# A change to a kernel

A Trainium2 kernel in raw Bass. Each change is traced through the code before it is run; then its result is given, and at the end why.

## The inputs

From the reference program:

~~~python
kernel_name = 'mk_xattn_ffn_d1_seqx_r4_cef4a8'
~~~

The reference program's inputs, by name, type and shape:

~~~text
x: float32 [16, 256, 512]
ctx_2048: float32 [16, 256, 512]
L0_xattn_Wq: float32 [256, 256]
L0_xattn_bq: float32 [256]
L0_xattn_Wk: float32 [256, 256]
L0_xattn_bk: float32 [256]
L0_xattn_Wv: float32 [256, 256]
L0_xattn_bv: float32 [256]
L0_xattn_Wo: float32 [256, 256]
L0_xattn_bo: float32 [256]
L0_ffn_A: float32 [8, 64, 512]
L0_ffn_B: float32 [8, 512, 64]
L0_ffn_Wr: float32 [8, 512]
L0_ffn_br: float32 [8]
~~~

## The kernel

This version passes the check below. Parts that the changes do not touch are left out, as marked.

~~~python
from contextlib import ExitStack
import concourse.bass as bass
from concourse import mybir
F32 = mybir.dt.float32
F32R = mybir.dt.float32r
ALU = mybir.AluOpType
ACT = mybir.ActivationFunctionType
X_AXIS = mybir.AxisListType.X
P = 128
BATCHES, C, T = 16, 256, 512
HEADS, KC = 16, 16
SCALE = float(KC) ** -0.5
E, R, D = 8, 64, 512
EPS = 1e-5
CH = C // P
DCH = D // P
QUADS = HEADS // 4
PIECES = T // P
STEPS = QUADS * PIECES
LAG = STEPS // 2
UNITS = 4 * STEPS
SPLIT_ROWS = 96
FULL_ROWS = SPLIT_ROWS + 2
NORM = 14
QUAD_NORM = [0, 3, 7, 10]
ROUTE = 10
BLOCKS = T // 32
V_ROW = 3 * (KC + 1) + 32
BANK_TURNS = [
    ("hidden1", "y0", "q0", "q1", "k1", "logits"),
    ("hidden_turn0", "hidden_turn1", "max0", "v0", "out0", "max2", "v1", "hidden0"),
    ("max3", "y1", "k0", "max1", "out1", "x_turn0", "x_turn1", "logit_turn"),
]
FIRST_TILE_OUT = [(1, 1), (2, 0), (2, 1), (2, 3), (3, 0), (3, 1)]
SECOND_TILE_OUT = [(3, 3), (4, 0), (4, 1), (4, 3), (5, 0), (5, 1)]
Q0, K0, V0 = [(5, 3), (6, 0), (6, 1)], [(6, 3), (7, 0), (7, 1)], [(7, 3), (8, 0), (8, 1)]
Q1, K1, V1 = [(8, 3), (9, 0), (9, 1)], [(11, 3), (12, 0), (12, 1)], [(13, 0), (13, 1)]
TURN_MAX = [(5, 0), (9, 0), (12, 0)]
OUT0, OUT1 = [(9, 3), (10, 0), (10, 1)], [(10, 3), (11, 0), (11, 1)]
FIRST_FULL, LAST_FULL = 3, BATCHES - 3
class Iteration:
    def __init__(self, b, looped=False):
        self.b, self.looped = b, looped
    def live(self, offset):
        return self.looped or 0 <= self.b + offset < BATCHES
def counts(n):
    return not isinstance(n, int) or n > 0
def stand_alone(eng, sem):
    eng.sem_inc(sem, 1)
def run_iterations(eng, body):
    for b in range(-1, FIRST_FULL):
        body(Iteration(b))
    with eng.Fori(FIRST_FULL, LAST_FULL + 1) as b:
        body(Iteration(b, looped=True))
    for b in range(LAST_FULL + 1, BATCHES + 2):
        body(Iteration(b))
def xattn_experts(nc, x, ctx_in, wq_t, wk_t, wv_t, wo_t, bq, bk, bv, bo, a_t, b_t, wr_t, br, out):
    with ExitStack() as stack:
        def sb(name, shape, dt=F32):
            return stack.enter_context(nc.sbuf_tensor(name, shape, dt))
        def bank(name):
            return stack.enter_context(nc.psum_tensor(name, [P, 512], F32))
        def sem(name):
            return stack.enter_context(nc.semaphore(name))
        def split(name, shape):
            return sb(f"{name}_hi", shape, F32R), sb(f"{name}_lo", shape, F32R)
        wq_parts = split("wq", [P, CH, C])
        wk_parts = split("wk", [P, CH, C])
        wv_parts = split("wv", [P, CH, C])
        wo_parts = split("wo", [P, CH, C])
        bq_sb = sb("bq_sb", [P, CH])
        bk_sb = sb("bk_sb", [P, CH])
        bv_sb = sb("bv_sb", [P, C])
        bo_sb = sb("bo_sb", [P, CH])
        a_parts = split("a", [P, DCH, E * R])
        b_parts = split("b", [P, DCH, D])
        wr_parts = split("wr", [P, DCH, E])
        br_sb = sb("br_sb", [E, 1])
        ident = sb("ident", [P, P])
        rank = sb("rank", [P, CH, E])
        minus_half = sb("minus_half", [P, CH])
        ctx_raw = sb("ctx_raw", [P, CH, T])
        ctx_parts = split("ctx", [P, CH, T])
        xn = sb("xn", [P, CH, T])
        xn_parts = split("xn", [P, CH, T])
        q_hi = sb("q_hi", [P, CH, T], F32R)
        q_lo = sb("q_lo", [P, CH, T], F32R)
        k_hi = sb("k_hi", [P, CH, T], F32R)
        k_lo = sb("k_lo", [P, CH, T], F32R)
        q_stack = sb("q_stack", [P, HEADS, T], F32R)
        k_stack = sb("k_stack", [P, HEADS, T], F32R)
        neg_max = sb("neg_max", [P, QUADS, 4, PIECES])
        max_rows = sb("max_rows", [4 * PIECES, 2, P], F32R)
        probs = sb("probs", [P, 2, 4, T])
        v_plain = sb("v_plain", [P, PIECES, C])
        v_ones = sb("v_ones", [P, QUADS, PIECES, V_ROW])
        turned = sb("turned", [P, BLOCKS, 32])
        inv_sum = sb("inv_sum", [P, BLOCKS, 1])
        normed = sb("normed", [P, BLOCKS, 32])
        heads_out = sb("heads_out", [P, T])
# ... lines 101 to 190 left out
        def heads_part(part, c):
            return xn_parts[part][:, 1, :] if c else heads0_parts[part][:, :]
        def quad_v(q):
            return v_ones[:, q, :, 0:4 * (KC + 1)].rearrange("p s (i k) -> p s i k", k=KC + 1)
# ... lines 195 to 211 left out
        def _(sp):
            def load_x(b):
                sp.dma_start(xn[:, :, :], x_view[b, :, :, :]).then_inc(x_in, 16)
            def load_ctx(b):
                sp.dma_start(ctx_raw[:, :, :], ctx_view[b, :, :, :]).then_inc(ctx_in_sem, 16)
            def stack_quad(b, q):
# ... lines 218 to 220 left out
                if counts(b * UNITS + (16 * q + 16 - UNITS)):
                    sp.wait_ge(s2_ready, b * UNITS + (16 * q + 16 - UNITS))
                else:
                    if q == 0:
                        sp.wait_ge(first_zeros_set, 2)
# ... lines 226 to 232 left out
            def stack_max(b, q):
                sp.wait_ge(max_lo_done, b * 4 + (q + 1))
                for n in range(2):
                    row = SPLIT_ROWS + n
                    to = q_stack[row:row + 1, 4 * q:4 * q + 4, :].rearrange("o h (s t) -> o (h s) t", t=P)
                    sp.dma_start(to.bitcast(F32), max_rows[:, n, :].bitcast(F32)).then_inc(max_rows_in[q], 16)
            def store(b, t):
                sp.wait_ge(y_done, b * 2 + (t + 1))
                stand_alone(sp, passed)
                sp.dma_start(out_view[b, :, t, :], y_out[:, t, :]).then_inc(out_stored[t], 16)
# ... lines 243 to 284 left out
        def _(pool):
# ... lines 286 to 298 left out
            def set_zeros(to, q):
                nc.gpsimd.memset(to[0:SPLIT_ROWS, 4 * q:4 * q + 4, :].bitcast(F32), 0.0).then_inc(pads_set, 1)
            def set_ones(q):
                nc.gpsimd.memset(k_stack[SPLIT_ROWS:FULL_ROWS, 4 * q:4 * q + 4, :].bitcast(F32),
                                 1.0).then_inc(pads_set, 1)
            def set_pads(q):
                n = (0, 2, 4, 7)[q]
                set_zeros(q_stack, q)
                pool.wait_ge(pads_set, n + 1)
                set_zeros(k_stack, q)
                pool.wait_ge(pads_set, n + 2)
                if q > 1:
                    set_ones(q)
                    pool.wait_ge(pads_set, n + 3)
# ... lines 313 to 315 left out
            def bias_v(b, q):
                pool.wait_ge(v_plain_done, b * 2 + 2)
                if counts(b * STEPS + (4 * q + 4 - STEPS)):
                    pool.wait_ge(pv_done, b * STEPS + (4 * q + 4 - STEPS))
                stand_alone(pool, passed)
                bias = bv_sb[:, 64 * q:64 * q + 64].rearrange("p (i k) -> p i k", k=KC)
                nc.gpsimd.tensor_tensor(
                    quad_v(q)[:, :, :, 0:KC], v_plain[:, :, 64 * q:64 * q + 64].rearrange("p s (i k) -> p s i k", k=KC),
                    bias.unsqueeze(1).to_broadcast([P, PIECES, 4, KC]), ALU.add).then_inc(v_ones_done, 1)
            def low_rest(raw, parts, c, need_sem, need, done):
                pool.wait_ge(need_sem, need)
                stand_alone(pool, passed)
                nc.gpsimd.tensor_tensor(parts[1][:, c, :], raw[:, c, :], parts[0][:, c, :],
                                        ALU.subtract).then_inc(done, 1)
            def heads_low(batch):
                pool.wait_ge(heads_hi_done, batch * 2 + 1)
                stand_alone(pool, passed)
                nc.gpsimd.tensor_tensor(heads_part(1, 0), heads_out[:, :], heads_part(0, 0),
                                        ALU.subtract).then_inc(heads_lo_done[0], 1)
            def split_ctx(batch):
                for c in range(CH):
                    low_rest(ctx_raw, ctx_parts, c, ctx_hi_done, batch * 2 + (c + 1), ctx_lo_done)
            def split_weights(splits, n):
                for (hi, lo), raw in splits:
                    pool.wait_ge(weights_hi_done, n + 1)
                    nc.gpsimd.tensor_tensor(lo[:, :, :], raw, hi[:, :, :], ALU.subtract).then_inc(weights_lo_done, 1)
                    n += 1
            def root(b, stats, mean_var, var_eps, rstd, stats_sem, need, var_sem, var_count, rstd_sem):
                pool.wait_ge(stats_sem, need)
                stand_alone(pool, passed)
                nc.gpsimd.tensor_scalar(var_eps, mean_var, EPS, None, ALU.add).then_inc(var_sem, 1)
                pool.wait_ge(var_sem, var_count)
                nc.gpsimd.tensor_tensor(rstd, var_eps, minus_half[:, 0:rstd.shape[1]],
                                        ALU.pow).then_inc(rstd_sem, 1)
# ... lines 350 to 364 left out
            def root1(batch):
                root(batch, stats1, mean_var1[:, :, 1], var_eps1[:, :], rstd1[:, :], stats1_done,
                     batch * 4 + 4, var1_done, batch + 1, rstd1_done)
# ... lines 368 to 398 left out
        def _(act):
            def exps(batch, step, i):
                act.wait_ge(s2_ready, batch * UNITS + (4 * step + i + 1))
                if i == 0:
                    if counts(batch * STEPS + (step - 1)):
                        act.wait_ge(pv_done, batch * STEPS + (step - 1))
                nc.scalar.activation(probs[:, step % 2, i, :], s2_bank[i % 2][:, :], ACT.Exp,
                                     scale=SCALE).then_inc(exp_done, 1)
            def high_part(batch, name, hi, bias, chunk, n):
                act.wait_ge(qk_ready, batch * 4 + (n + 1))
                for q in (2 * chunk, 2 * chunk + 1):
                    if counts(batch * 96):
                        act.wait_ge(stack_in[q], batch * 96)
                nc.scalar.activation(hi[:, chunk, :], bank_of[name][:, :], ACT.Identity,
                                     bias=bias[:, chunk:chunk + 1]).then_inc(qk_hi_done, 1)
            def v_out(batch, half):
                act.wait_ge(v_ready, batch * 2 + (half + 1))
                if counts(batch * 4):
                    act.wait_ge(v_ones_done, batch * 4)
                nc.scalar.copy(v_plain[:, 2 * half:2 * half + 2, :].rearrange("p s c -> p (s c)"),
                               bank_of[f"v{half}"][:, :]).then_inc(v_plain_done, 1)
            def max_high(batch, q):
                act.wait_ge(max_turned, batch * 4 + (q + 1))
                if q:
                    act.wait_ge(max_rows_in[q - 1], batch * 32 + 32)
                else:
                    if counts(batch * 32):
                        act.wait_ge(max_rows_in[QUADS - 1], batch * 32)
                nc.scalar.copy(max_rows[:, 0, :], bank_of[f"max{q}"][0:4 * PIECES, 0:P]).then_inc(max_hi_done, 1)
            def x_turn(batch, t):
                act.wait_ge(x_turned, batch * 2 + (t + 1))
                if counts(batch * 2):
                    act.wait_ge(y_ready, batch * 2)
                nc.scalar.copy(xn2_t_parts[0][:, t, :, :].rearrange("p d r -> p (d r)"),
                               bank_of[f"x_turn{t}"][:, :]).then_inc(xn2_t_hi_done, 1)
            def hidden_turn(batch, t):
                act.wait_ge(hidden_turned, batch * 2 + (t + 1))
                act.wait_ge(hidden_ready, batch * 2 + 2)
                nc.scalar.copy(hidden_t_parts[0][:, t, :, :].rearrange("p d r -> p (d r)"),
                               bank_of[f"hidden_turn{t}"][:, :]).then_inc(hidden_t_hi_done, 1)
            def ctx_high(batch, c):
                act.wait_ge(ctx_in_sem, batch * 16 + 16)
                if counts(batch * 2):
                    act.wait_ge(v_ready, batch * 2)
                nc.scalar.copy(ctx_parts[0][:, c, :], ctx_raw[:, c, :]).then_inc(ctx_hi_done, 1)
            def xn_high(batch, c):
                act.wait_ge(xn_done, batch * 2 + (c + 1))
                if counts(batch * 4 - 1):
                    act.wait_ge(qk_ready, batch * 4 - 1)
                if counts(batch * 2 - 4):
                    act.wait_ge(out_ready, batch * 2 - 4)
                nc.scalar.copy(xn_parts[0][:, c, :], xn[:, c, :]).then_inc(xn_hi_done, 1)
            def heads_high(batch, c, last_use):
                act.wait_ge(norm_done, batch * NORM + (QUAD_NORM[2 * c + 1] + 4))
                if counts(batch * 2):
                    act.wait_ge(out_ready, batch * 2)
                if last_use:
                    act.wait_ge(qk_ready, batch * 4 + 11)
                nc.scalar.copy(heads_part(0, c), heads_out[:, :]).then_inc(heads_hi_done, 1)
            def split_weights(splits):
                for (hi, _), raw in splits:
                    nc.scalar.copy(hi[:, :, :], raw).then_inc(weights_hi_done, 1)
            def logits_out(batch):
                act.wait_ge(logits_ready, batch + 1)
                if counts(batch):
                    act.wait_ge(logit_turned, batch)
                nc.scalar.activation(logits_t[:, :], bank_of["logits"][0:E, 0:CH * P], ACT.Identity,
                                     bias=br_sb[:, 0:1]).then_inc(logits_t_done, 1)
            def logit_exp(batch):
                act.wait_ge(route_done, batch * ROUTE + 3)
                nc.scalar.activation(exp_logit[:, :, :], below_top[:, :, :], ACT.Exp).then_inc(exp_logit_done, 1)
            def iteration(it):
                b = it.b
                if not it.looped and b == 0:
                    act.wait_ge(later_weights_in, 16 * len(later_loads))
                    split_weights(later_splits)
                for s in range(STEPS):
                    for i in range(5):
                        if it.live(-2):
                            if (s, i) in ((0, 4), (1, 4)):
                                hidden_turn(b - 2, s)
                        if it.live(-1):
                            if (s, i) == (1, 2):
                                max_high(b - 1, 3)
                            if (s, i) == (2, 4):
                                heads_high(b - 1, 0, False)
                            if (s, i) == (9, 3):
                                heads_high(b - 1, 1, it.live(1))
                            if s in (12, 13) and i == 4:
                                x_turn(b - 1, s - 12)
                            if (s, i) == (14, 4):
                                logits_out(b - 1)
                            if (s, i) == (15, 4):
                                logit_exp(b - 1)
                        if it.live(0):
                            if (s, i) in ((5, 2), (9, 2), (12, 2)):
                                max_high(b, (s - 5 + (s == 12)) // 4)
                        if it.live(1):
                            if it.live(0) and (s, i) in ((0, 2), (2, 1)):
                                ctx_high(b + 1, s // 2)
                            if it.live(0) and (s, i) in ((3, 1), (4, 1)):
                                xn_high(b + 1, s - 3)
                            if (s, i) == (6, 3):
                                high_part(b + 1, "q0", q_hi, bq_sb, 0, 0)
                            if (s, i) == (7, 3):
                                high_part(b + 1, "k0", k_hi, bk_sb, 0, 1)
                            if (s, i) == (9, 1):
                                v_out(b + 1, 0)
                            if (s, i) == (9, 3):
                                high_part(b + 1, "q1", q_hi, bq_sb, 1, 2)
                            if (s, i) == (12, 3):
                                high_part(b + 1, "k1", k_hi, bk_sb, 1, 3)
                            if (s, i) == (13, 3):
                                v_out(b + 1, 1)
                        if not it.looped and b == 0 and (s, i) == (LAG, 0):
                            act.wait_ge(weights_lo_done, len(first_splits) + 3)
                        if i < 4 and s < LAG and it.live(-1):
                            exps(b - 1, s + LAG, i)
                        if i < 4 and s >= LAG and it.live(0):
                            exps(b, s - LAG, i)
            act.wait_ge(first_weights_in, 16 * len(first_loads))
            split_weights(first_splits[:1])
            for c in range(CH):
                xn_high(0, c)
            split_weights(first_splits[1:2])
            for c in range(CH):
                ctx_high(0, c)
            split_weights(first_splits[2:])
            run_iterations(act, iteration)
        @block.vector
        def _(dve):
            def set_zeros(to):
                nc.vector.memset(to[0:SPLIT_ROWS, 0:4, :].bitcast(F32), 0.0).then_inc(first_zeros_set, 1)
            def row_max(batch, q, piece, i):
                dve.wait_ge(s1_ready, batch * UNITS + (16 * q + 4 * piece + i + 1))
                nc.vector.tensor_reduce(neg_max[:, q, i, piece:piece + 1], s1_bank[i % 2][:, :], X_AXIS, ALU.max,
                                        negate=True).then_inc(max_done, 1)
            def max_low(batch, q):
                dve.wait_ge(max_hi_done, batch * 4 + (q + 1))
                nc.vector.tensor_tensor(max_rows[:, 1, :], bank_of[f"max{q}"][0:4 * PIECES, 0:P], max_rows[:, 0, :],
                                        ALU.subtract).then_inc(max_lo_done, 1)
            def low_part(batch, name, hi, lo, bias, chunk, n):
                dve.wait_ge(qk_hi_done, batch * 4 + (n + 1))
                nc.vector.scalar_tensor_tensor(
                    out=lo[:, chunk, :], in0=bank_of[name][:, :], scalar=bias[:, chunk:chunk + 1],
                    in1=hi[:, chunk, :], op0=ALU.add, op1=ALU.subtract).then_inc(qk_lo_done, 1)
            def turn_quad(batch, q):
                first = batch * NORM + QUAD_NORM[q]
                if counts(first):
                    dve.wait_ge(norm_done, first)
                dve.wait_ge(pv_done, batch * STEPS + (4 * q + 4))
                nc.vector.transpose(turned[:, :, :].rearrange("p n k -> p (n k)"),
                                    pv_bank[:, :]).then_inc(norm_done, 1)
            def normalise(batch, q):
                first = batch * NORM + QUAD_NORM[q]
                dve.wait_ge(norm_done, first + 1)
                nc.vector.reciprocal(inv_sum[:, :, :], turned[:, :, KC:KC + 1]).then_inc(norm_done, 1)
                dve.wait_ge(norm_done, first + 2)
                half = slice(KC * (q % 2), KC * (q % 2) + KC)
                nc.vector.tensor_tensor(normed[:, :, half], turned[:, :, 0:KC],
                                        inv_sum[:, :, :].to_broadcast([P, BLOCKS, KC]),
                                        ALU.mult).then_inc(norm_done, 1)
            def turn_back(batch, q):
                dve.wait_ge(norm_done, batch * NORM + (QUAD_NORM[q] + 3))
                if q == 3:
                    dve.wait_ge(heads_lo_done[0], batch + 1)
                elif counts(batch):
                    dve.wait_ge(heads_lo_done[1], batch)
                nc.vector.transpose(heads_out[:, :], normed[:, :, :].rearrange("p n k -> p (n k)")).then_inc(norm_done, 1)
            def heads_low(batch):
                dve.wait_ge(heads_hi_done, batch * 2 + 2)
                nc.vector.tensor_tensor(heads_part(1, 1), heads_out[:, :], heads_part(0, 1),
                                        ALU.subtract).then_inc(heads_lo_done[1], 1)
            def low_rest(raw, parts, c, need_sem, need, done):
                dve.wait_ge(need_sem, need)
                nc.vector.tensor_tensor(parts[1][:, c, :], raw[:, c, :], parts[0][:, c, :],
                                        ALU.subtract).then_inc(done, 1)
            def turned_low(parts, name, t, need_sem, need, done):
                dve.wait_ge(need_sem, need)
                hi, lo = (part[:, t, :, :].rearrange("p d r -> p (d r)") for part in parts)
                nc.vector.tensor_tensor(lo, bank_of[f"{name}{t}"][:, :], hi, ALU.subtract).then_inc(done, 1)
            def statistics(c, source, stats, done):
                nc.vector.bn_stats(stats[:, c, :], source[:, c, :]).then_inc(done, 1)
            def mean_variance(batch, c, stats, mean_var, done):
                dve.wait_ge(done, batch * 4 + (2 * c + 1))
                stand_alone(dve, passed)
                nc.vector.bn_aggr(mean_var[:, c, :], stats[:, c, :]).then_inc(done, 1)
            def scale_rows(c, to, source, mean_var, rstd, done):
                nc.vector.tensor_scalar(to[:, c, :], source[:, c, :], mean_var[:, c, 0:1], rstd[:, c:c + 1],
                                        ALU.subtract, ALU.mult).then_inc(done, 1)
            def statistics1(batch, c):
                dve.wait_ge(x_in, batch * 16 + 16)
                statistics(c, xn, stats1, stats1_done)
            def layernorm1(batch, c):
                dve.wait_ge(rstd1_done, batch + 1)
                scale_rows(c, xn, xn, mean_var1, rstd1, xn_done)
            def residual(batch, c):
                dve.wait_ge(out_ready, batch * 2 + (c + 1))
                dve.wait_ge(x_again_in, batch * 16 + 16)
                nc.vector.scalar_tensor_tensor(
                    out=x2[:, c, :], in0=bank_of[f"out{c}"][:, :], scalar=bo_sb[:, c:c + 1],
                    in1=x2[:, c, :], op0=ALU.add, op1=ALU.add).then_inc(x2_done, 1)
            def statistics2(batch, c):
                dve.wait_ge(x2_done, batch * 2 + (c + 1))
                statistics(c, x2, stats2, stats2_done)
            def layernorm2(batch, c):
                dve.wait_ge(rstd2_done, batch * 2 + (c + 1))
                if counts(batch * 16):
                    dve.wait_ge(out_stored[c], batch * 16)
                scale_rows(c, xn2, x2, mean_var2, rstd2, xn2_done)
# ... lines 609 to 616 left out
                nc.vector.tensor_reduce(top[:, :, :], logit[:, :, :], X_AXIS, ALU.max).then_inc(route_done, 1)
                dve.wait_ge(route_done, n + 2)
                nc.vector.tensor_tensor(below_top[:, :, :], logit[:, :, :], top[:, :, :].to_broadcast(wide),
                                        ALU.subtract).then_inc(route_done, 1)
                nc.vector.tensor_tensor(is_top[:, :, :], logit[:, :, :], top[:, :, :].to_broadcast(wide),
                                        ALU.is_equal).then_inc(route_done, 1)
            def route_choice(batch):
                n = batch * ROUTE
                wide = [P, CH, E]
                dve.wait_ge(route_done, n + 4)
                nc.vector.tensor_tensor(top_rank[:, :, :], is_top[:, :, :], rank[:, :, :],
                                        ALU.mult).then_inc(route_done, 1)
                dve.wait_ge(route_done, n + 5)
                nc.vector.tensor_reduce(best_rank[:, :, :], top_rank[:, :, :], X_AXIS,
                                        ALU.max).then_inc(route_done, 1)
                dve.wait_ge(route_done, n + 6)
                nc.vector.tensor_tensor(chosen[:, :, :], top_rank[:, :, :], best_rank[:, :, :].to_broadcast(wide),
                                        ALU.is_equal).then_inc(route_done, 1)
            def route_gate(batch):
                n = batch * ROUTE
                wide = [P, CH, E]
                dve.wait_ge(exp_logit_done, batch + 1)
                nc.vector.tensor_reduce(exp_sum[:, :, :], exp_logit[:, :, :], X_AXIS,
                                        ALU.add).then_inc(route_done, 1)
                dve.wait_ge(route_done, n + 8)
                nc.vector.reciprocal(weight[:, :, :], exp_sum[:, :, :]).then_inc(route_done, 1)
                dve.wait_ge(route_done, n + 9)
                nc.vector.scalar_tensor_tensor(
                    out=gate[:, :, :], in0=chosen[:, :, :], scalar=1.0 / R, in1=weight[:, :, :].to_broadcast(wide),
                    op0=ALU.mult, op1=ALU.mult).then_inc(route_done, 1)
            def gate_hidden(batch, t):
                dve.wait_ge(route_done, batch * ROUTE + ROUTE)
                dve.wait_ge(hidden_ready, batch * 2 + (t + 1))
                nc.vector.tensor_tensor(
                    hidden[:, t, :].rearrange("p (e r) -> p e r", e=E),
                    bank_of[f"hidden{t}"][:, :].rearrange("p (e r) -> p e r", e=E),
                    gate[:, t, :].unsqueeze(2).to_broadcast([P, E, R]), ALU.mult).then_inc(hidden_done, 1)
            def result(batch, t):
                dve.wait_ge(y_ready, batch * 2 + (t + 1))
                nc.vector.tensor_tensor(y_out[:, t, :], bank_of[f"y{t}"][:, :], x2[:, t, :],
                                        ALU.add).then_inc(y_done, 1)
            def iteration(it):
                b = it.b
                if not it.looped and b == 0:
                    dve.wait_ge(later_weights_in, 16 * len(later_loads))
                for s in range(STEPS):
                    for i in range(4):
                        if it.live(0):
                            row_max(b, s // PIECES, s % PIECES, i)
                        if it.live(-2):
                            if (s, i) == (0, 0):
                                route_gate(b - 2)
                            if (s, i) == (0, 1):
                                gate_hidden(b - 2, 0)
                            if (s, i) == (0, 3):
                                gate_hidden(b - 2, 1)
                            if (s, i) in ((1, 1), (3, 0)):
                                turned_low(hidden_t_parts, "hidden_turn", s // 2, hidden_t_hi_done,
                                           b * 2 + (s // 2 - 3), hidden_t_lo_done)
                            if (s, i) in ((4, 0), (6, 0)):
                                result(b - 2, s // 2 - 2)
                        if it.live(-1):
                            if (s, i) in ((1, 0), (4, 3), (8, 3)):
                                turn_quad(b - 1, s // 4 + 1)
                            if (s, i) in ((2, 0), (5, 0), (9, 0)):
                                normalise(b - 1, 1 if s == 2 else s // 4 + 1)
                            if (s, i) == (1, 3):
                                max_low(b - 1, 3)
                            if (s, i) in ((2, 2), (9, 1)):
                                turn_back(b - 1, 1 if s == 2 else 3)
                            if (s, i) in ((11, 1), (12, 0)):
                                mean_variance(b - 1, s - 11, stats2, mean_var2, stats2_done)
                            if (s, i) == (10, 0):
                                heads_low(b - 1)
                            if (s, i) in ((10, 2), (11, 2)):
                                residual(b - 1, s - 10)
                            if (s, i) in ((11, 0), (11, 3)):
                                statistics2(b - 1, i // 3)
                            if (s, i) in ((12, 1), (13, 0)):
                                layernorm2(b - 1, s - 12)
                            if (s, i) in ((13, 1), (14, 1)):
                                turned_low(xn2_t_parts, "x_turn", s - 13, xn2_t_hi_done, b * 2 + (s - 14),
                                           xn2_t_lo_done)
                            if (s, i) == (15, 2):
                                route_start(b - 1)
                            if (s, i) == (15, 3):
                                route_choice(b - 1)
                        if it.live(0):
                            if (s, i) in ((5, 3), (9, 2), (12, 2)):
                                max_low(b, (s - 5 + (s == 12)) // 4)
                            if (s, i) == (12, 3):
                                turn_quad(b, 0)
                            if (s, i) == (14, 0):
                                normalise(b, 0)
                        if it.live(1) and it.live(0):
                            if (s, i) in ((2, 3), (3, 2)):
                                layernorm1(b + 1, s - 2)
                        if it.live(2):
                            if (s, i) in ((14, 3), (15, 1)):
                                mean_variance(b + 2, s - 14, stats1, mean_var1, stats1_done)
                            if (s, i) in ((14, 2), (15, 0)):
                                statistics1(b + 2, s - 14)
                        if it.live(1):
                            if (s, i) == (7, 0):
                                low_part(b + 1, "q0", q_hi, q_lo, bq_sb, 0, 0)
                            if (s, i) == (8, 0):
                                low_part(b + 1, "k0", k_hi, k_lo, bk_sb, 0, 1)
                            if (s, i) == (10, 0):
                                low_part(b + 1, "q1", q_hi, q_lo, bq_sb, 1, 2)
                            if (s, i) == (13, 2):
                                low_part(b + 1, "k1", k_hi, k_lo, bk_sb, 1, 3)
            set_zeros(q_stack)
            for c in range(CH):
                statistics1(0, c)
                mean_variance(0, c, stats1, mean_var1, stats1_done)
            set_zeros(k_stack)
            for c in range(CH):
                layernorm1(0, c)
            for c in range(CH):
                low_rest(xn, xn_parts, c, xn_hi_done, c + 1, xn_lo_done)
            for c in range(CH):
                low_rest(ctx_raw, ctx_parts, c, ctx_hi_done, c + 1, ctx_lo_done)
            dve.wait_ge(first_weights_in, 16 * len(first_loads))
            dve.wait_ge(ident_set, 6)
            run_iterations(dve, iteration)
        @block.tensor
        def _(pe):
            def scores_for_max(batch, s, i):
                q, head, rows = s // PIECES, 4 * (s // PIECES) + i, slice(P * (s % PIECES), P * (s % PIECES) + P)
                if s % PIECES == 0 and i == 0:
                    pe.wait_ge(stack_in[q], batch * 96 + 96)
                if counts(batch * UNITS + (4 * s + i - 1)):
                    pe.wait_ge(max_done, batch * UNITS + (4 * s + i - 1))
                nc.tensor.matmul(s1_bank[i % 2][:, :], q_stack[0:SPLIT_ROWS, head, rows],
                                 k_stack[0:SPLIT_ROWS, head, :], start=True, stop=True).then_inc(s1_ready, 1)
            def scores_less_max(batch, s, i):
                q, head, rows = s // PIECES, 4 * (s // PIECES) + i, slice(P * (s % PIECES), P * (s % PIECES) + P)
                if s % PIECES == 0 and i == 0:
                    pe.wait_ge(max_rows_in[q], batch * 32 + 32)
                if counts(batch * UNITS + (4 * s + i - 1)):
                    pe.wait_ge(exp_done, batch * UNITS + (4 * s + i - 1))
                nc.tensor.matmul(s2_bank[i % 2][:, :], k_stack[0:FULL_ROWS, head, rows],
                                 q_stack[0:FULL_ROWS, head, :], start=True, stop=True).then_inc(s2_ready, 1)
            def probs_times_v(batch, s):
                q, piece = s // PIECES, s % PIECES
                if piece == 0:
                    pe.wait_ge(v_ones_done, batch * 4 + (q + 1))
                    last = QUAD_NORM[q - 1] if q else QUAD_NORM[QUADS - 1] - NORM
                    if counts(batch * NORM + (last + 1)):
                        pe.wait_ge(norm_done, batch * NORM + (last + 1))
                pe.wait_ge(exp_done, batch * UNITS + (4 * s + 4))
                for i in range(4):
                    last = nc.tensor.matmul(pv_bank[32 * i:32 * i + 32, :], v_ones[:, q, piece, (KC + 1) * i:(KC + 1) * i + 32],
                                            probs[:, s % 2, i, :], start=piece == 0, stop=piece == PIECES - 1)
                last.then_inc(pv_done, 1)
            def products(chunks):
                return [(part, other, chunk) for part, other in ((0, 0), (0, 1), (1, 0)) for chunk in range(chunks)]
            def project(name, weights, source, c, n):
                part, w_part, kc = products(CH)[n]
                return nc.tensor.matmul(bank_of[name][:, :], weights[w_part][:, kc, P * c:P * c + P],
                                        source[part][:, kc, :], start=n == 0, stop=n == len(products(CH)) - 1)
# ... lines 778 to 850 left out
            def turn_max(it, off, q):
                b = it.b
                if q == 3 and it.live(-2):
                    pe.wait_ge(route_done, b * ROUTE + (1 - 2 * ROUTE))
                elif q == 3:
                    pe.wait_ge(max_lo_done, b * 4 - 2)
                elif q == 0 and it.live(-2):
                    pe.wait_ge(hidden_t_lo_done, b * 2 - 2)
                elif q == 0:
                    pe.wait_ge(v_plain_done, b * 2 + 2)
                elif q == 1 and it.live(1):
                    pe.wait_ge(qk_lo_done, b * 4 + 6)
                elif q == 1:
                    pe.wait_ge(y_done, b * 2 - 2)
                elif it.live(-1):
                    pe.wait_ge(x2_done, b * 2 - 1)
                else:
                    pe.wait_ge(v_plain_done, b * 2 + 3)
                pe.wait_ge(max_done, (b + off) * UNITS + (16 * q + 16))
                nc.tensor.matmul(bank_of[f"max{q}"][0:4 * PIECES, 0:P], neg_max[:, q, :, :].rearrange("p h s -> p (h s)"),
                                 ident[:, :], start=True, stop=True).then_inc(max_turned, 1)
            def turn_x(batch, t):
                if t == 0:
                    pe.wait_ge(x2_done, batch * 2 + 2)
                else:
                    pe.wait_ge(xn2_t_lo_done, batch * 2 + 1)
                pe.wait_ge(xn2_done, batch * 2 + (t + 1))
                for d in range(DCH):
                    last = nc.tensor.transpose(bank_of[f"x_turn{t}"][:, P * d:P * d + P],
                                               xn2[:, t, P * d:P * d + P], ident[:, :])
                last.then_inc(x_turned, 1)
            def router(it, half):
                if half == 0:
                    if it.live(1):
                        pe.wait_ge(qk_lo_done, it.b * 4 + 8)
                    pe.wait_ge(xn2_t_hi_done, it.b * 2)
                else:
                    pe.wait_ge(xn2_t_lo_done, it.b * 2)
                for n in range(6 * half, 6 * half + 6):
                    part, w_part, d = products(DCH)[n]
                    last = nc.tensor.matmul(bank_of["logits"][0:E, 0:CH * P], wr_parts[w_part][:, d, :],
                                            xn2_t_parts[part][:, :, d, :], start=n == 0, stop=n == 11)
                if half == 1:
                    last.then_inc(logits_ready, 1)
            def turn_logits(batch):
                pe.wait_ge(logits_t_done, batch + 1)
                stand_alone(pe, passed)
                for t in range(CH):
                    last = nc.tensor.transpose(bank_of["logit_turn"][:, E * t:E * t + E],
                                               logits_t[:, P * t:P * t + P], ident[0:E, 0:E])
                last.then_inc(logit_turned, 1)
            def expert_in(it, batch, t, unit):
                if unit == 0:
                    if t == 0 and it.live(1):
                        pe.wait_ge(v_plain_done, it.b * 2 + 4)
                    elif t == 0 and it.live(0):
                        pe.wait_ge(max_lo_done, it.b * 4 + 3)
                    pe.wait_ge(xn2_t_hi_done, batch * 2 + (t + 1))
                for n in range(3 * unit, 3 * unit + 3):
                    if n == 2 * DCH:
                        pe.wait_ge(xn2_t_lo_done, batch * 2 + (t + 1))
                    part, a_part, d = products(DCH)[n]
                    last = nc.tensor.matmul(bank_of[f"hidden{t}"][:, :], xn2_t_parts[part][:, t, d, :],
                                            a_parts[a_part][:, d, :], start=n == 0, stop=n == 11)
                if unit == 3:
                    last.then_inc(hidden_ready, 1)
            def turn_hidden(batch, t):
                if t == 1:
                    pe.wait_ge(hidden_t_lo_done, batch * 2 + 1)
                pe.wait_ge(hidden_done, batch * 2 + (t + 1))
                for d in range(DCH):
                    last = nc.tensor.transpose(bank_of[f"hidden_turn{t}"][:, P * d:P * d + P],
                                               hidden[:, t, P * d:P * d + P], ident[:, :])
                last.then_inc(hidden_turned, 1)
            def expert_out(it, batch, t, unit):
                if unit == 0:
                    if t == 0:
                        pe.wait_ge(hidden_done, batch * 2 + 2)
                    elif it.live(-1):
                        pe.wait_ge(max_lo_done, it.b * 4)
                    pe.wait_ge(hidden_t_hi_done, batch * 2 + (t + 1))
                for n in range(2 * unit, 2 * unit + 2):
                    if n == 2 * DCH:
                        pe.wait_ge(hidden_t_lo_done, batch * 2 + (t + 1))
                    part, b_part, d = products(DCH)[n]
                    last = nc.tensor.matmul(bank_of[f"y{t}"][:, :], hidden_t_parts[part][:, t, d, :],
                                            b_parts[b_part][:, d, :], start=n == 0, stop=n == 11)
                if unit == 5:
                    last.then_inc(y_ready, 1)
            def beside(it, s, i):
                b = it.b
                if it.live(-2):
                    if s == 0 and i < 3:
                        expert_in(it, b - 2, 1, i + 1)
                    if (s, i) == (0, 3):
                        turn_hidden(b - 2, 0)
                if it.live(-1) and (s, i) == (1, 0):
                    turn_max(it, -1, 3)
                if it.live(-2):
                    if (s, i) == (1, 3):
                        turn_hidden(b - 2, 1)
                    if (s, i) in FIRST_TILE_OUT:
                        expert_out(it, b - 2, 0, FIRST_TILE_OUT.index((s, i)))
                    if (s, i) in SECOND_TILE_OUT:
                        expert_out(it, b - 2, 1, SECOND_TILE_OUT.index((s, i)))
                if it.live(0) and (s, i) in TURN_MAX:
                    turn_max(it, 0, TURN_MAX.index((s, i)))
                if it.live(1):
                    if (s, i) in Q0:
                        query(it, 0, Q0.index((s, i)))
                    if (s, i) in K0:
                        key(it, 0, K0.index((s, i)))
                    if (s, i) in V0:
                        value(it, 0, V0.index((s, i)), len(V0))
                    if (s, i) in Q1:
                        query(it, 1, Q1.index((s, i)))
                if it.live(-1):
                    if (s, i) in OUT0:
                        output(it, 0, OUT0.index((s, i)))
                    if (s, i) in OUT1:
                        output(it, 1, OUT1.index((s, i)))
                if it.live(1):
                    if (s, i) in K1:
                        key(it, 1, K1.index((s, i)))
                    if (s, i) in V1:
                        value(it, 1, V1.index((s, i)), len(V1))
                if it.live(-1):
                    if (s, i) in ((12, 3), (13, 3)):
                        turn_x(b - 1, s - 12)
                    if s == 14 and i in (0, 2):
                        expert_in(it, b - 1, 0, i // 2)
                    if s == 14 and i in (1, 3):
                        router(it, i // 2)
                    if s == 15 and i in (0, 2):
                        expert_in(it, b - 1, 0, 2 + i // 2)
                    if (s, i) == (15, 1):
                        turn_logits(b - 1)
                    if (s, i) == (15, 3):
                        expert_in(it, b - 1, 1, 0)
            def iteration(it):
                b = it.b
                if not it.looped and b == 1:
                    pe.wait_ge(weights_lo_done, len(first_splits) + len(later_splits))
                for s in range(STEPS):
                    for i in range(4):
                        if it.live(0):
                            scores_for_max(b, s, i)
                        if s < LAG and it.live(-1):
                            scores_less_max(b - 1, s + LAG, i)
                        if s >= LAG and it.live(0):
                            scores_less_max(b, s - LAG, i)
                        if i == 2:
                            if s <= LAG and it.live(-1):
                                probs_times_v(b - 1, s + LAG - 1)
                            if s > LAG and it.live(0):
                                probs_times_v(b, s - LAG - 1)
                        beside(it, s, i)
            pe.wait_ge(first_weights_in, 16 * len(first_loads))
            pe.wait_ge(ident_set, 6)
            run_iterations(pe, iteration)
def kernel(**inputs):
    import numpy as np
    import concourse.bacc as bacc
    from concourse.bass_utils import run_bass_kernel_spmd
    a = {name: np.asarray(value) for name, value in inputs.items()}
    x, ctx = a["x"], a["ctx_2048"]
    def columns(w):
        return w.reshape(w.shape[0], -1, P).transpose(2, 1, 0)
    def by_quad(w):
        return w.reshape(QUADS, 4, KC, -1).transpose(0, 2, 1, 3).reshape(HEADS * KC, -1)
    def chunks(v):
        return v.reshape(CH, P).transpose(1, 0)
    wo = a["L0_xattn_Wo"].reshape(C, CH, 2, 4, KC).transpose(3, 2, 4, 1, 0).reshape(P, CH, C)
    expert_b = a["L0_ffn_B"].transpose(0, 2, 1).reshape(DCH, P, D).transpose(1, 0, 2)
    arrays = {
        "x": x, "ctx_in": ctx,
        "wq_t": columns(by_quad(a["L0_xattn_Wq"])), "wk_t": columns(by_quad(a["L0_xattn_Wk"])),
        "wv_t": columns(a["L0_xattn_Wv"]), "wo_t": wo,
        "bq": chunks(by_quad(a["L0_xattn_bq"])), "bk": chunks(by_quad(a["L0_xattn_bk"])),
        "bv": a["L0_xattn_bv"], "bo": chunks(a["L0_xattn_bo"]),
        "a_t": columns(a["L0_ffn_A"].reshape(E * R, D)), "b_t": expert_b,
        "wr_t": columns(a["L0_ffn_Wr"]), "br": a["L0_ffn_br"].reshape(E, 1),
    }
    arrays = {f"{name}_dram": np.ascontiguousarray(value) for name, value in arrays.items()}
    nc = bacc.Bacc("TRN2", target_bir_lowering=False, num_devices=1)
    args = [nc.dram_tensor(name, v.shape, mybir.dt.from_np(v.dtype), kind="ExternalInput").ap()
            for name, v in arrays.items()]
    args.append(nc.dram_tensor("out_dram", (BATCHES, C, T), F32, kind="ExternalOutput").ap())
    xattn_experts(nc, *args)
    r = run_bass_kernel_spmd(nc, [arrays], core_ids=[0])
    return r.results[0]["out_dram"]
~~~

## The check

Each version is built for the chip and then run in the instruction-level simulator with its race detector on. The run must end, and the outputs must be finite and agree with the reference within bounds. A version can fail by a data race, a semaphore race, a deadlock, NaN or inf, wrong values, a read of memory that it has not written, or a refusal by the build. The simulator fills memory that was never written with NaN and refuses most reads of bytes that still belong to an earlier tile.

## Change 1, to the kernel above

~~~diff
--- before.py
+++ after.py
@@ -17,7 +17,7 @@
 QUADS = HEADS // 4
 PIECES = T // P
 STEPS = QUADS * PIECES
-LAG = STEPS // 2
+LAG = 6
 UNITS = 4 * STEPS
 SPLIT_ROWS = 96
 FULL_ROWS = SPLIT_ROWS + 2
@@ -35,7 +35,7 @@
 SECOND_TILE_OUT = [(3, 3), (4, 0), (4, 1), (4, 3), (5, 0), (5, 1)]
 Q0, K0, V0 = [(5, 3), (6, 0), (6, 1)], [(6, 3), (7, 0), (7, 1)], [(7, 3), (8, 0), (8, 1)]
 Q1, K1, V1 = [(8, 3), (9, 0), (9, 1)], [(11, 3), (12, 0), (12, 1)], [(13, 0), (13, 1)]
-TURN_MAX = [(5, 0), (9, 0), (12, 0)]
+TURN_MAX = [(4, 1), (8, 1), (12, 0)]
 OUT0, OUT1 = [(9, 3), (10, 0), (10, 1)], [(10, 3), (11, 0), (11, 1)]
 FIRST_FULL, LAST_FULL = 3, BATCHES - 3
 class Iteration:
@@ -478,11 +478,11 @@
                             if (s, i) in ((0, 4), (1, 4)):
                                 hidden_turn(b - 2, s)
                         if it.live(-1):
-                            if (s, i) == (1, 2):
+                            if (s, i) == (0, 3):
                                 max_high(b - 1, 3)
                             if (s, i) == (2, 4):
                                 heads_high(b - 1, 0, False)
-                            if (s, i) == (9, 3):
+                            if (s, i) == (9, 2):
                                 heads_high(b - 1, 1, it.live(1))
                             if s in (12, 13) and i == 4:
                                 x_turn(b - 1, s - 12)
@@ -491,8 +491,8 @@
                             if (s, i) == (15, 4):
                                 logit_exp(b - 1)
                         if it.live(0):
-                            if (s, i) in ((5, 2), (9, 2), (12, 2)):
-                                max_high(b, (s - 5 + (s == 12)) // 4)
+                            if s in (4, 8, 12) and i == 2:
+                                max_high(b, s // 4 - 1)
                         if it.live(1):
                             if it.live(0) and (s, i) in ((0, 2), (2, 1)):
                                 ctx_high(b + 1, s // 2)
@@ -513,7 +513,7 @@
                         if not it.looped and b == 0 and (s, i) == (LAG, 0):
                             act.wait_ge(weights_lo_done, len(first_splits) + 3)
                         if i < 4 and s < LAG and it.live(-1):
-                            exps(b - 1, s + LAG, i)
+                            exps(b - 1, s + STEPS - LAG, i)
                         if i < 4 and s >= LAG and it.live(0):
                             exps(b, s - LAG, i)
             act.wait_ge(first_weights_in, 16 * len(first_loads))
@@ -676,17 +676,17 @@
                             if (s, i) in ((4, 0), (6, 0)):
                                 result(b - 2, s // 2 - 2)
                         if it.live(-1):
-                            if (s, i) in ((1, 0), (4, 3), (8, 3)):
-                                turn_quad(b - 1, s // 4 + 1)
-                            if (s, i) in ((2, 0), (5, 0), (9, 0)):
-                                normalise(b - 1, 1 if s == 2 else s // 4 + 1)
-                            if (s, i) == (1, 3):
+                            if (s, i) in ((2, 3), (6, 3)):
+                                turn_quad(b - 1, s // 4 + 2)
+                            if (s, i) in ((1, 0), (5, 0), (7, 1)):
+                                normalise(b - 1, {1: 1, 5: 2, 7: 3}[s])
+                            if (s, i) == (1, 0):
                                 max_low(b - 1, 3)
-                            if (s, i) in ((2, 2), (9, 1)):
-                                turn_back(b - 1, 1 if s == 2 else 3)
+                            if (s, i) in ((1, 2), (7, 3)):
+                                turn_back(b - 1, 1 if s == 1 else 3)
                             if (s, i) in ((11, 1), (12, 0)):
                                 mean_variance(b - 1, s - 11, stats2, mean_var2, stats2_done)
-                            if (s, i) == (10, 0):
+                            if (s, i) == (9, 3):
                                 heads_low(b - 1)
                             if (s, i) in ((10, 2), (11, 2)):
                                 residual(b - 1, s - 10)
@@ -702,11 +702,11 @@
                             if (s, i) == (15, 3):
                                 route_choice(b - 1)
                         if it.live(0):
-                            if (s, i) in ((5, 3), (9, 2), (12, 2)):
-                                max_low(b, (s - 5 + (s == 12)) // 4)
+                            if (s, i) in ((4, 3), (8, 3), (12, 2)):
+                                max_low(b, s // 4 - 1)
+                            if (s, i) in ((10, 3), (14, 3)):
+                                turn_quad(b, s // 4 - 2)
                             if (s, i) == (12, 3):
-                                turn_quad(b, 0)
-                            if (s, i) == (14, 0):
                                 normalise(b, 0)
                         if it.live(1) and it.live(0):
                             if (s, i) in ((2, 3), (3, 2)):
@@ -944,7 +944,7 @@
                         expert_in(it, b - 2, 1, i + 1)
                     if (s, i) == (0, 3):
                         turn_hidden(b - 2, 0)
-                if it.live(-1) and (s, i) == (1, 0):
+                if it.live(-1) and (s, i) == (0, 1):
                     turn_max(it, -1, 3)
                 if it.live(-2):
                     if (s, i) == (1, 3):
@@ -996,12 +996,12 @@
                         if it.live(0):
                             scores_for_max(b, s, i)
                         if s < LAG and it.live(-1):
-                            scores_less_max(b - 1, s + LAG, i)
+                            scores_less_max(b - 1, s + STEPS - LAG, i)
                         if s >= LAG and it.live(0):
                             scores_less_max(b, s - LAG, i)
                         if i == 2:
                             if s <= LAG and it.live(-1):
-                                probs_times_v(b - 1, s + LAG - 1)
+                                probs_times_v(b - 1, s + STEPS - LAG - 1)
                             if s > LAG and it.live(0):
                                 probs_times_v(b, s - LAG - 1)
                         beside(it, s, i)
~~~

### Trace

1. The diff, hunk by hunk.
   - `LAG` goes from 8 to 6. This moves `scores_less_max`, `exps` and `probs_times_v`, and the Act wait on `weights_lo_done` at `(LAG, 0)`.
   - `TURN_MAX` becomes (4,1), (8,1), (12,0). It touches max0, max1 and max2 in banks 1 and 2.
   - Act: `max_high` 3 moves to (0,3), `heads_high` 1 to (9,2), and `max_high` 0..2 to (4,2), (8,2), (12,2). The `exps` step becomes `s + STEPS - LAG`.
   - DVE: `turn_quad`, `normalise`, `turn_back`, `max_low` and `heads_low` move. They touch turned, inv_sum, normed, heads_out, `norm_done` and `max_lo_done`.
   - PE: turn_max 3 moves to (0,1). The index of `scores_less_max` becomes `s + STEPS - LAG`, and that of `probs_times_v` becomes `s + STEPS - LAG - 1`.

2. Are all steps still covered once and in order? For s=0..5 the second scores do batch b-1 steps 10..15, and for s=6..15 batch b steps 0..9. PV with `s <= LAG` does b-1 steps 9..15 at s=0..6, and `s > LAG` does b steps 0..8 at s=7..15. Act uses the same split. `batch * UNITS + (4 * step + i + 1)` therefore rises by one each time, and nothing is skipped.

3. Do the probs slots hold? Exps of step k run at s=k+6 and wait `pv_done` for k-1, so for PV step k-2. PE issues that at s=k+5, i=2. Across batches, step 0 at s=6 waits 16b-1, which is step 14, issued at s=5. PV step 15 at (6,2) waits for all 64 exps, and the last of them is at s=5. No cycle here.

4. DVE norm chain, expected counts 0,3,7,10,14.
   - Quad 0's PV ends at s=10 i=2; turn (10,3), normalise (12,3), count 3.
   - Quad 1's PV ends at (14,2). Turn (14,3): `s // 4 - 2` = 1. Normalise at (1,0) of the next trip, turn_back (1,2), count 7.
   - Quad 2's PV step 11 is at s=2. Turn (2,3) with 0+2=2, normalise (5,0), count 10.
   - Quad 3's step 15 is at s=6. Turn (6,3) with 1+2=3, normalise (7,1), turn_back (7,3), count 14.
   
   The order equals QUAD_NORM. Each turn waits `norm_done >= first`, so turned and normed are free. Every read after a write on DVE keeps its wait.

5. Does PE stall for good on pv_bank? Step 4 at (11,2) needs the turn at (10,3). Step 8 at (15,2) needs (14,3), step 12 at (3,2) needs (2,3), and the next step 0 at (7,2) needs (6,3). Each turn follows row_max of the same slot, which PE fed earlier. The `last + 1` wait also keeps PE off the bank while DVE reads it.

6. Heads. `heads_high(b-1, 0)` at (2,4) needs count 7, from (1,2). Pool's low part follows, and turn_back 3 at (7,3) waits `heads_lo_done[0]`. `heads_high(b-1, 1)` at (9,2) needs count 14, from (7,3), and `qk_ready` 4(b-1)+11 = 4(b+1)+3, the q1 projection whose last unit is at PE (9,1). DVE `heads_low` at (9,3) needs Act (9,2), which needs only exps through (9,1). PE at (10,1) needs row_max (9,3), which DVE issues before `heads_low`. The next turn_back 1 waits `heads_lo_done[1]`, so heads_out is not overwritten early.

7. Row maxima. Quad 0's maxima end at (3,3); turn at PE (4,1), Act (4,2), DVE (4,3), needed at (6,0). Quad 1: (8,1), (8,2), (8,3), needed at (10,0). Quad 2: (12,0), (12,2), (12,2), needed at (14,0). Quad 3: (0,1), (0,3), (1,0), needed at (2,0), where step 12 = 2+10. `max_high` waits `max_rows_in` of the previous quad, which is earlier each time. `(s // 4 - 1)` gives 0,1,2.

8. Bank order around the moved turns.
   - max3 at (0,1) waits `route_done` 10(b-2)+1, the first route instruction at DVE (15,2) of the preceding trip. For b=1 it waits max_lo 2, already met in trip 0.
   - max0 at (4,1) waits `hidden_t_lo_done` 2b-2, from DVE (3,0). For b=0 and b=1 it waits v_plain 2b+2, from the previous trip.
   - max1 at (8,1) waits `qk_lo_done` 4b+6, the k0 low part at DVE (8,0). That needs Act (7,3), which needs exps (7,2). With b=15 it waits y_done 2b-2, from DVE (6,0).
   
   The sequence in `BANK_TURNS` is unchanged, and y1 still waits max_lo 4b.

9. SP queue: its loop is left out. The printed waits allow a comparison of event times. `stack_quad(b, q)` waits for the second scores of batch b-1; those events now fall at s=9, 13, 1, 5 instead of 11, 15, 3, 7. The maxima fall at (8,3), (12,2), (1,0), (4,3), so the interleaving is as it was. If `store(b-2, 1)` stood before `stack_max(b, 0)`, its y_done comes at DVE (6,0), which needs only PE's first score of (6,0), issued before the blocked one. The slack to quad 3's need shrank from s=4 to s=2. A load waiting on Act (2,1) in between would hang, but no printed line shows one.

10. Pool: its loop is left out. `bias_v(b, 3)` needs pv 16b, now at (6,2). PV of step 0 at (7,2) needs only `v_ones_done` 4b+1, from v_plain complete in the previous trip. `v_out(b+1, 0)` at (9,1) needs 4(b+1), thus quad 3's bias after s=6. Consistent.

11. Start-up. Act's `weights_lo_done` wait now stands at (6,0), still ahead of the first exps. The high splits it depends on are issued at the top of trip 0, and the wait still guards all writes of probs. Are the ones rows of k_stack ready at s=6? `n = (0, 2, 4, 7)[q]` puts two increments before quad 1's zeros, consistent with ones set earlier. PE has also already passed quad 1's `stack_in` at s=4. The stack_quad lines that tie this down are hidden.

12. Tail, b=16: the second scores do batch 15 steps 10..15, PV ends at s=6, and turns, normalises and heads run under `live(-1)`. b=17 has only the `live(-2)` work. No missing increment.

13. Weighing: no fault follows from the printed lines. The riskiest new access is max3 written to bank 2 at (0,1), closed by `pe.wait_ge(route_done, b * ROUTE + (1 - 2 * ROUTE))`. Next is the tight quad 3 chain to PE (2,0), whose SP order is unseen. The forecast is that the version passes, with a deadlock as the remaining risk.

Verdict before the run: it passes the check (chance of passing: 82 in 100).

### Result

The version passed the check.

## Why change 1 passed

A near version deadlocked:

~~~text
DeadlockException: Deadlock detected!
simulate(): machine quiescent with 19 timeline(s) still parked — deadlock:
  core 0 I-1102: parked on SemWait { wait: SyncWait { sync_type: semaphore, id: 130, ant_name: Some("s2_ready"), wait_mode: sem_ge_imm, wait_value: Some(64), wait_reg: None }, receive_overhead_ns: 8 }
  core 0 I-162: parked on SemWait { wait: SyncWait { sync_type: semaphore, id: 130, ant_name: Some("s2_ready"), wait_mode: sem_ge_imm, wait_value: Some(64), wait_reg: None }, receive_overhead_ns: 0 }
[cut]
~~~

From that version to this one:

~~~diff
--- before.py
+++ after.py
@@ -680,5 +680,5 @@
                                 turn_quad(b - 1, s // 4 + 2)
                             if (s, i) in ((1, 0), (5, 0), (7, 1)):
-                                normalise(b - 1, (s + 1) // 2 - (s == 7))
+                                normalise(b - 1, {1: 1, 5: 2, 7: 3}[s])
                             if (s, i) == (1, 0):
                                 max_low(b - 1, 3)
~~~

The place most easily broken is the DVE norm chain, because one semaphore, `norm_done`, counts all four quads in the order of `QUAD_NORM = [0, 3, 7, 10]`. Each `normalise` waits for `first + 1`, so it must follow the `turn_quad` of the same quad. Here `turn_quad(b - 1, 2)` at (2,3) raises the count to 14(b-1)+8, and `{1: 1, 5: 2, 7: 3}[s]` makes (5,0) normalise quad 2, which waits for exactly that.

The near version used `(s + 1) // 2 - (s == 7)`, which gives 1, 3, 3. At (5,0) of trip b=1 DVE then waits for `norm_done` 11 while it stands at 8. The turn of quad 3 that would raise it comes later on the same queue, at (6,3).

The message fits. `row_max` (5,0) had brought `max_done` to 85. PE's `scores_for_max` at (5,3) needs 86, so `scores_less_max` never issues its 64th product. The two printed parks on `s2_ready` 64 are likely Act's exp of step 15, i=3, and SP's `stack_quad(1, 3)`. The DVE wait is not in the printed part. The rule comes from the code: an in-order queue may not wait for a count that only its own later instruction reaches.

On a chip. No chip run of this version is shown, and a pass in the simulator leaves that open.

The trace in hindsight. The forecast was right. Step 4 decided it: it paired each turn with its normalise and found the counts 3, 7, 10 and 14 in the order of `QUAD_NORM`, which is what the near version broke. Step 5 added that PE is not held off `pv_bank` for ever. Steps 9, 10 and 11 rested partly on left-out lines: the SP loop, the Pool loop and the start-up of quad 1's ones rows. The pass settles those doubts for the simulator: the SP order does not hang with quad 3's rows needed at (2,0), and no read of unset k_stack rows occurs.

To carry over. When a change of pipeline lag moves steps that share one counting semaphore, evaluate each index expression at every slot it is called from, and check that the waited count is reached by instructions earlier on that queue or on another engine that can still run.
